# A change to a kernel

A Trainium2 kernel in Tile for eight cores. Each change is traced through the code before it is run; then its result is given, and at the end why.

## The inputs

The reference program's inputs, by name, type and shape, before any split over the cores:

~~~text
x: bfloat16 [2708, 128]
adj: bfloat16 [2708, 2708]
L0_gnn_W: bfloat16 [128, 128]
L0_gnn_b: bfloat16 [128]
L1_gnn_Wq: bfloat16 [1024, 128]
L1_gnn_Wk: bfloat16 [1024, 128]
L1_gnn_Wv: bfloat16 [1024, 128]
L1_gnn_Wo: bfloat16 [128, 1024]
L2_gnn_W_n: bfloat16 [128, 128]
L2_gnn_b_n: bfloat16 [128]
L2_gnn_W_c: bfloat16 [128, 128]
L2_gnn_b_c: bfloat16 [128]
L2_gnn_gamma: bfloat16 [128]
L2_gnn_beta: bfloat16 [128]
L3_gnn_weight: bfloat16 [128, 128]
L3_gnn_bias: bfloat16 [128]
L3_gnn_w1: bfloat16 [128, 256]
L3_gnn_b1: bfloat16 [128]
~~~

## The kernel

This version passes the check below. Parts that the changes do not touch are left out, as marked.

~~~python
from contextlib import ExitStack
import numpy as np
import concourse.bass as bass
import concourse.tile as tile
from concourse import mybir
BF = mybir.dt.bfloat16
F32 = mybir.dt.float32
AF = mybir.ActivationFunctionType
OP = mybir.AluOpType
AX = mybir.AxisListType
PSUM = bass.MemoryType.PSUM
RIGHT = "right"
N, D = 2708, 128
NT = 22
NH = 16
CH = 452
HALF = 3 * CH
NP = 2 * HALF
N0 = [0, N - HALF]
RG = [0, 84, 169, 253]
WIN = 86
GROUPS = [list(range(8))]
TAIL0 = N - 32
GRP = [7] * 16 + [8] * 2
KT = []
for _q, _n in enumerate(GRP):
    KT += [(_q, _h) for _h in range(1 if _n == 7 else 2)]
NK = len(KT)
def subset_tables():
    m = np.zeros((128, NK, 128), np.float32)
    mc = np.zeros((128, NK, 128), np.float32)
    wn = np.zeros((128, NK), np.float32)
    f0 = np.concatenate([[0], np.cumsum(GRP)])
    for kt, (q, h) in enumerate(KT):
        for r in range(128):
            bits = [(r >> b) & 1 for b in range(7)] + ([h] if GRP[q] == 8 else [])
            for b, v in enumerate(bits):
                (m if v else mc)[f0[q] + b, kt, r] = 1.0
            wn[r, kt] = GRP[q] - sum(bits)
    return m, mc, wn
def tw(i):
    return 128 if i < 21 else 20
def cs(k, t):
    return 677 * (k // 2) + 339 * (k % 2) + 113 * t
def cw(k, t):
    return 112 if (k % 2 == 1 and t == 2) else 113
def input_shard_spec():
    return {}
def kernel(tc, ins, outs):
    nc = tc.nc
    out = outs[0]
    x, adj = ins["x"], ins["adj"]
    ident_d = nc.inline_tensor(np.eye(128, dtype=np.float32), name="ident_c")
    mt = np.zeros((8, 128, 4), np.float32)
# ... lines 55 to 62 left out
    m_, mc_, wn_ = subset_tables()
    bft = mybir.dt.np(BF)
    subs_d = nc.inline_tensor(m_.reshape(128, NK * 128).astype(bft), name="subs_c")
    subc_d = nc.inline_tensor(mc_.reshape(128, NK * 128).astype(bft), name="subc_c")
# ... lines 67 to 70 left out
    vd = nc.dram_tensor("vd", [339 * 1024], BF)
    qd = nc.dram_tensor("qd", [8, NH * NP], BF)
    dvec = nc.dram_tensor("dvec", [N], F32)
    ajd = nc.dram_tensor("ajd", [128, NT * 339], BF)
    kd = nc.dram_tensor("kd", [8, NH * N], BF)
    od = nc.dram_tensor("od", [8, NH * N], BF)
    wod = nc.dram_tensor("wod", [8, 128, 128], BF)
    pid = nc.sync.partition_id()
    half = pid & 1
    why = "the core index is below 8"
    own = nc.s_assert_within((pid >> 1) * 677 + half * 339, 0, 2370, skip_runtime_bounds_check_because=why)
    shr = nc.s_assert_within((pid >> 1) * 677 + 338, 0, 2369, skip_runtime_bounds_check_because=why)
    nc.scalar.preload_act_table_set("natural_log_exp_and_others")
    def inv_sqrt_margin(pool, tl, P, T):
        z = pool.tile([P, T], F32, name=f"ism{P}")
        nc.vector.tensor_scalar(out=z[:], in0=tl[:], scalar1=1e-18, scalar2=None, op0=OP.max)
        nc.scalar.activation(out=z[:], in_=z[:], func=AF.Ln)
        nc.scalar.activation(out=z[:], in_=z[:], func=AF.Exp, scale=0.5)
        nz = pool.tile([P, T], F32, name=f"isn{P}")
        nc.vector.tensor_scalar(out=nz[:], in0=tl[:], scalar1=0.0, scalar2=None, op0=OP.is_gt)
        nc.vector.tensor_tensor(out=z[:], in0=z[:], in1=nz[:], op=OP.mult)
        nc.vector.tensor_scalar(out=z[:], in0=z[:], scalar1=1e-8, scalar2=None, op0=OP.add)
        r = pool.tile([P, T], F32, name=f"isr{P}")
        nc.vector.reciprocal(out=r[:], in_=z[:])
        return r
    def load_own(eng, tl, src):
        eng.dma_start(out=tl[:, 0:2, :], in_=src[bass.ds(own, 226), :].rearrange("(t p) d -> p t d", p=113))
        eng.dma_start(out=tl[0:112, 2, :], in_=src[bass.ds(own + 226, 112), :])
        eng.dma_start(out=tl[112:113, 2, :], in_=src[bass.ds(shr, 1), :])
    def layernorm(pool, src, P, T, outt, eps):
        st = pool.tile([P, T, 6], F32, name="ln_st")
        mv = pool.tile([P, T, 2], F32, name="ln_mv")
        rs = pool.tile([P, T], F32, name="ln_rs")
        for t in range(T):
            nc.vector.bn_stats(out=st[:, t, :], in_=src[:, t, :])
            nc.vector.bn_aggr(out=mv[:, t, :], in_=st[:, t, :])
        nc.scalar.activation(out=rs[:], in_=mv[:, :, 1], func=AF.Ln, bias=eps[:P])
        nc.scalar.activation(out=rs[:], in_=rs[:], func=AF.Exp, scale=-0.5)
        for t in range(T):
            nc.vector.tensor_scalar(out=outt[:, t, :], in0=src[:, t, :], scalar1=mv[:, t, 0:1],
                                    scalar2=rs[:, t:t + 1], op0=OP.subtract, op1=OP.mult)
    with tc.tile_pool(name="glob", bufs=1) as G:
        identf = G.tile([128, 128], F32, name="identf")
        ident = G.tile([128, 128], BF, name="ident")
        mk = G.tile([128, 4], F32, name="mk")
        eps = G.tile([128, 1], F32, name="eps")
        x1 = G.tile([113, 3, 128], F32, name="x1")
        nc.sync.dma_start(out=identf[:], in_=ident_d[:])
        nc.sync.dma_start(out=mk[:], in_=mask_d[bass.ds(pid, 1), :, :].rearrange("a p c -> p (a c)"))
        nc.vector.memset(eps[:], 1e-5)
        nc.vector.tensor_copy(out=ident[:], in_=identf[:])
        PCS = [(0, 8), (8, 16), (16, 22)]
        with ExitStack() as AS:
            A = AS.enter_context(tc.tile_pool(name="attn", bufs=1))
            EA = [A.tile([128, b - a, 8, 339], BF, name=f"EA{a}") for a, b in PCS]
            h1T = A.tile([128, 339], BF, name="h1T")
            dg = A.tile([113, 8, 3], F32, name="dg")
            TS = ExitStack()
            T = TS.enter_context(tc.tile_pool(name="prep", bufs=1, side=RIGHT, reuse_waits="tile"))
            PP = TS.enter_context(tc.tile_pool(name="pp", bufs=1, space=PSUM))
            XS = ExitStack()
            BS = ExitStack()
            B = BS.enter_context(tc.tile_pool(name="early", bufs=1, side=RIGHT, reuse_waits="tile"))
            S = XS.enter_context(tc.tile_pool(name="sa", bufs=1, reuse_waits="tile"))
            bank = [PP.tile([128, 512], F32, name=f"bank{i_}") for i_ in range(5)]
            for b_ in bank:
                nc.vector.memset(b_[:], 0.0)
            bi = [0]
            def nbank():
                bi[0] += 1
                return bank[bi[0] % 5]
            def tpt():
                return PP.tile([128, 8, 128], BF, name="tp", tag="tp", bufs=3)
            at = [B.tile([113, N], BF, name=f"at{t}") for t in range(3)]
            for t in range(3):
                if t < 2:
                    nc.sync.dma_start(out=at[t][:], in_=adj[bass.ds(own + 113 * t, 113), :])
                else:
                    nc.sync.dma_start(out=at[t][0:112, :], in_=adj[bass.ds(own + 226, 112), :])
                    nc.sync.dma_start(out=at[t][112:113, :], in_=adj[bass.ds(shr, 1), :])
            xa = B.tile([128, NT, 128], BF, name="xa")
            nc.gpsimd.memset(xa[:, 21, :], 0.0)
            nc.scalar.dma_start(out=xa[:, 0:21, :], in_=x[0:2688, :].rearrange("(t p) d -> p t d", p=128))
            nc.scalar.dma_start(out=xa[0:20, 21, :], in_=x[2688:2708, :])
            W0 = S.tile([128, 128], BF, name="W0")
            nc.scalar.dma_start(out=W0[:], in_=ins["L0_gnn_W"][:, :])
            b0 = S.tile([1, 128], BF, name="b0")
            nc.scalar.dma_start(out=b0[:], in_=ins["L0_gnn_b"][None, :])
            one1 = S.tile([1, 128], BF, name="one1")
            nc.gpsimd.memset(one1[:], 1.0)
            xo = S.tile([113, 3, 128], BF, name="xo")
            load_own(nc.sync, xo, x)
            wo = T.tile([128, 1024], BF, name="wo")
            nc.sync.dma_start(out=wo[:, 0:512], in_=ins["L1_gnn_Wo"][:, bass.ds(half * 512, 512)])
            nc.sync.dma_start(out=wo[:, 512:1024], in_=ins["L1_gnn_Wo"][:, bass.ds(512 - half * 512, 512)])
            zc = T.tile([8, 64], BF, name="zc")
            nc.gpsimd.memset(zc[:], 0.0)
            nc.sync.dma_start(out=qd[:, :].rearrange("h (v r) -> h v r", r=678)[:, :, 677:678], in_=zc[:].unsqueeze(2))
            down = S.tile([113, 3], F32, name="down")
            adjTo = S.tile([128, NT, 339], BF, name="adjTo")
            eo = [S.tile([128, b - a, 339], BF, name=f"eo{a}") for a, b in PCS]
            for t in range(3):
                nc.vector.tensor_reduce(out=down[:, t:t + 1], in_=at[t][:], axis=AX.X, op=OP.add)
            diso = inv_sqrt_margin(S, down, 113, 3)
            ideg = G.tile([113, 3], F32, name="ideg")
            nc.vector.tensor_scalar(out=ideg[:], in0=down[:], scalar1=0.0, scalar2=None, op0=OP.is_equal)
            nc.vector.tensor_tensor(out=ideg[:], in0=ideg[:], in1=down[:], op=OP.add)
            nc.vector.reciprocal(out=ideg[:], in_=ideg[:])
            nc.gpsimd.memset(adjTo[:, 21, :], 0.0)
            for pi, (a, b) in enumerate(PCS):
                for t in range(3):
                    cl = slice(t * 113, (t + 1) * 113)
                    ps = tpt()
                    for m in range(a, b):
                        if m < 21:
                            nc.tensor.transpose(ps[:, m - a, :113], at[t][:, m * 128:m * 128 + 128], ident[0:113, 0:113])
                        else:
                            for c in range(4):
                                nc.tensor.transpose(ps[32 * c:32 * c + 32, m - a, :113], at[t][:, TAIL0:N], ident[0:113, 0:113])
                    if b == 22:
                        nc.tensor.transpose(ps[0:20, 6, :113], at[t][:, 2688:N], ident[0:113, 0:113])
                    nc.scalar.activation(out=eo[pi][:, :, cl], in_=ps[:, 0:b - a, :113], func=AF.Exp, scale=2.0)
                    e_ = min(b, 21)
                    nc.vector.tensor_copy(out=adjTo[:, a:e_, cl], in_=ps[:, 0:e_ - a, :113])
                    if b == 22:
                        nc.vector.tensor_copy(out=adjTo[0:20, 21, cl], in_=ps[0:20, 6, :113])
            with tc.collective(replica_groups=GROUPS, shared_outs=[dg[:]] + [e[:] for e in EA], sems=4) as cc:
                cc.remote_dma_broadcast_einops(dg[:], diso[:], remote_sem=cc.sems[0], repeat="R p f -> S p R f")
                for pi in range(3):
                    cc.remote_dma_broadcast_einops(EA[pi][:], eo[pi][:], remote_sem=cc.sems[pi + 1], repeat="R p m c -> S p m R c")
                cc.wait_inc(cc.sems[0], 16, acquire=[dg[:]])
                for pi in range(3):
                    cc.wait_inc(cc.sems[pi + 1], 16, acquire=[EA[pi][:]])
            nc.sync.dma_start(out=ajd[:, :], in_=adjTo[:].rearrange("p m c -> p (m c)"))
            h0T = B.tile([128, NT, 128], BF, name="h0T")
            layernorm(S, xa, 128, NT, xa, eps)
            for a in range(0, NT, 8):
                b = min(a + 8, NT)
                ps = tpt()
                for m in range(a, b):
                    nc.tensor.transpose(ps[:, m - a, :], xa[:, m, :], ident[:])
                nc.vector.tensor_scalar(out=h0T[:, a:b, :], in0=ps[:, 0:b - a, :], scalar1=0.0, scalar2=None, op0=OP.max)
            dis = S.tile([128, NT], F32, name="dis")
            nc.gpsimd.memset(dis[:], 1.0)
            dvv = dvec[:].rearrange("(u r) -> u r", u=4)
            dgv = dg[:].rearrange("p (u s) t -> p u s t", s=2)
            for s in range(2):
                for t in range(3):
                    w = cw(s, t)
                    c0 = 339 * s + 113 * t
                    (nc.sync, nc.scalar)[s].dma_start(out=dvv[:, c0:c0 + w].rearrange("u p -> p u"), in_=dgv[0:w, :, s, t])
            nc.sync.dma_start(out=dis[:, 0:21], in_=dvec[0:2688].rearrange("(t p) -> p t", p=128))
            nc.scalar.dma_start(out=dis[0:20, 21:22], in_=dvec[2688:2708].unsqueeze(1))
            wT = []
            for i_, nm in enumerate(("L1_gnn_Wv", "L1_gnn_Wk", "L1_gnn_Wq")):
                wl = T.tile([128, 8, 128], BF, name="wl", tag="wl", bufs=2)
                nc.sync.dma_start(out=wl[:, 0:4, :], in_=ins[nm][bass.ds(half * 512, 512), :].rearrange("(b p) d -> p b d", p=128))
                nc.sync.dma_start(out=wl[:, 4:8, :], in_=ins[nm][bass.ds(512 - half * 512, 512), :].rearrange("(b p) d -> p b d", p=128))
                ps = tpt()
                for b in range(8):
                    nc.tensor.transpose(ps[:, b, :], wl[:, b, :], ident[:])
                w = T.tile([128, 1024], BF, name=f"wT{i_}")
                nc.scalar.copy(out=w[:].rearrange("p (b c) -> p b c", b=8), in_=ps[:])
                wT.append(w)
            fcs = xa
            for a in range(0, NT, 4):
                b = min(a + 4, NT)
                ps = nbank()[:].rearrange("p (a c) -> p a c", c=128)
                for m in range(a, b):
                    nc.tensor.matmul(ps[:, m - a, :], lhsT=h0T[:, m, :], rhs=W0[:], start=True, stop=False)
                    nc.tensor.matmul(ps[:, m - a, :], lhsT=one1[:, :], rhs=b0[:], start=False, stop=True)
                nc.vector.tensor_tensor(out=fcs[:, a:b, :], in0=ps[:, 0:b - a, :],
                                        in1=dis[:, a:b].unsqueeze(2).to_broadcast([128, b - a, 128]), op=OP.mult)
            for t in range(3):
                ps = nbank()
                for m in range(NT):
                    mw = tw(m)
                    nc.tensor.matmul(ps[:113, 0:128], lhsT=adjTo[:mw, m, t * 113:(t + 1) * 113], rhs=fcs[:mw, m, :],
                                     start=m == 0, stop=m == NT - 1)
                nc.vector.scalar_tensor_tensor(out=x1[:, t, :], in0=ps[:113, 0:128], scalar=diso[:, t:t + 1], in1=xo[:, t, :],
                                               op0=OP.mult, op1=OP.add)
            h1 = S.tile([113, 3, 128], BF, name="h1")
            layernorm(T, x1, 113, 3, h1, eps)
            ps = tpt()
            for t in range(3):
                nc.tensor.transpose(ps[:, t, 0:113], h1[:, t, :], ident[0:113, 0:113])
            nc.vector.tensor_scalar(out=h1T[:].rearrange("p (t c) -> p t c", t=3), in0=ps[:, 0:3, 0:113],
                                    scalar1=0.0, scalar2=None, op0=OP.max)
            hA = T.tile([128, 339], BF, name="hA")
            hB = T.tile([128, 339], BF, name="hB")
            nc.gpsimd.memset(hB[:], 0.0)
            nc.vector.tensor_scalar(out=hA[:], in0=h1T[:], scalar1=mk[:, 1:2], scalar2=None, op0=OP.mult)
            nc.vector.scalar_tensor_tensor(out=hA[:, 1:339], in0=h1T[:, 0:338], scalar=mk[:, 0:1], in1=hA[:, 1:339],
# ... lines 264 to 270 left out
            T2 = T2S.enter_context(tc.tile_pool(name="prep2", bufs=1, side=RIGHT, reuse_waits="tile"))
            vn = T2.tile([113, 3, 1024], BF, name="vn")
            for t in range(3):
                for s in range(2):
# ... lines 275 to 277 left out
                    if s:
                        nc.scalar.copy(out=vn[:, t, s * 512:(s + 1) * 512], in_=ps[:113, :])
                    else:
                        nc.vector.tensor_copy(out=vn[:, t, s * 512:(s + 1) * 512], in_=ps[:113, :])
            nc.sync.dma_start(out=vd[:].rearrange("(t p c) -> p t c", t=3, p=113), in_=vn[:])
            for i_, wp in ((0, wT[1]), (1, wT[2])):
                dst = T2.tile([128, WIN * 128], BF, name="qk", tag="qk")
                dv = dst[:].rearrange("p (r c) -> p c r", c=128)
                for i, c0 in enumerate(range(0, 128, 5)):
                    n = min(5, 128 - c0)
                    ps = nbank()
                    for c in range(c0, c0 + n):
                        for g in range(4):
                            nc.tensor.matmul(ps[32 * g:32 * g + 8, (c - c0) * WIN:(c - c0 + 1) * WIN],
                                             lhsT=wp[:, c * 8:c * 8 + 8], rhs=hX[c // 64][:, RG[g]:RG[g] + WIN],
                                             start=True, stop=True)
                    src = ps[:, 0:n * WIN].rearrange("p (c r) -> p c r", r=WIN)
                    if i % 2:
                        nc.scalar.copy(out=dv[:, c0:c0 + n, :], in_=src)
                    else:
                        nc.vector.tensor_copy(out=dv[:, c0:c0 + n, :], in_=src)
                for g in range(4):
                    lo = 4 * g * N - RG[g] * 128
                    eng = nc.sync if g % 2 else nc.scalar
                    if i_ == 0:
                        eng.dma_start(out=kd[:, 4 * g * N:4 * (g + 1) * N], in_=dst[32 * g:32 * g + 8, lo:lo + 4 * N])
                    else:
                        eng.dma_start(out=qd[:, 4 * g * NP:4 * (g + 1) * NP].rearrange("h (v r) -> h v r", r=678)[:, :, 0:677],
                                      in_=dst[32 * g:32 * g + 8, lo:lo + 4 * N].rearrange("h (v r) -> h v r", r=677))
            XS.close()
            Q = AS.enter_context(tc.tile_pool(name="qkv", bufs=1, reuse_waits="tile"))
            va = Q.tile([128, NH, 21, 16], BF, name="va")
            vt = Q.tile([128, 4, 16], BF, name="vt")
            kts = Q.tile([128, 4, 4, 32], BF, name="kts")
            ks = [Q.tile([128, N], BF, name=f"ks{a}") for a in range(4)]
            qss = [Q.tile([96, NP], BF, name=f"qs{i_}") for i_ in range(2)]
            tlf = Q.tile([128, 16], F32, name="tlf")
            nc.vector.memset(kts[:], 0.0)
            nc.vector.memset(ks[0][:], 0.0)
            nc.gpsimd.memset(va[:, 0:4], 1.0)
            nc.gpsimd.memset(va[:, 4:16], 1.0)
            for a in range(1, 4):
                nc.gpsimd.memset(ks[a][:], 0.0)
            nc.sync.dma_start(out=tlf[:], in_=tail_d[:, :])
            nc.vector.tensor_copy(out=vt[:], in_=tlf[:].unsqueeze(1).to_broadcast([128, 4, 16]))
            def load_qs(b):
                for c in range(3):
                    nc.sync.dma_start(out=qss[b % 2][32 * c:32 * c + 32, :],
                                      in_=qd[:, 4 * b * NP:4 * (b + 1) * NP].rearrange("h (a n) -> a h n", a=4))
            def load_ks(b, a):
                o = (4 * b + a) * N
                for c in range(3):
                    nc.sync.dma_start(out=ks[a][32 * c + 8 * a:32 * c + 8 * a + 8, :], in_=kd[:, o:o + N])
            def load_va(hh):
                o = hh * N * 8
                nc.sync.dma_start(out=va[:, hh, :, 0:8], in_=vd[o:o + 21504].rearrange("(m p h) -> p m h", p=128, h=8))
            load_ks(0, 0)
            load_qs(0)
            load_va(0)
            for a in range(4):
                for c in range(3):
                    nc.sync.dma_start(out=kts[32 * c + 8 * a:32 * c + 8 * a + 8, :, a, :],
                                      in_=kd[:, :].rearrange("h (b a n) -> a h b n", b=4, a=4)[a, :, :, TAIL0:N])
                nc.sync.dma_start(out=vt[32 * a + 12:32 * a + 32, :, 0:8],
                                  in_=vd[0:NH * N * 8].rearrange("(b a z) -> a b z", b=4, a=4)[a, :, 21504:21664].rearrange("b (p h) -> p b h", h=8))
            for hh in range(1, NH):
                load_va(hh)
            for b in range(16):
                ps = tpt()
                for c in range(8):
                    cc_ = b * 8 + c
                    nc.tensor.transpose(ps[0:8, c, :], wo[:, cc_ * 8:cc_ * 8 + 8], ident[:])
                wob = T.tile([8, 8, 128], BF, name="wob", tag="wob")
                nc.vector.tensor_copy(out=wob[:], in_=ps[0:8, :, :])
                nc.sync.dma_start(out=wod[:, b * 8:(b + 1) * 8, :], in_=wob[:])
            T2S.close()
            TS.close()
            with tc.tile_pool(name="pe", bufs=4, side=RIGHT) as EP, tc.tile_pool(name="po", bufs=2, side=RIGHT) as OPL, \
                    tc.tile_pool(name="ps", bufs=2, space=PSUM) as PS, tc.tile_pool(name="pacc", bufs=1, space=PSUM) as PC:
                accs = []
                for i in range(2):
                    a_ = PC.tile([128, 339], F32, name=f"acc{i}")
                    nc.vector.memset(a_[:], 1.0)
                    accs.append(a_)
                it = 0
                def score(lhs, b, hf, m, pool, tag, a2s):
                    qs = qss[b % 2]
                    ps = PS.tile([128, 3, 512], F32, name="sc", tag="sc")
                    for c in range(3):
                        n0 = HALF * hf + c * CH
                        if a2s:
                            for a2 in range(4):
                                nc.tensor.matmul(ps[32 * a2:32 * a2 + 32, c, 0:CH], lhsT=kts[32 * c:32 * c + 32, b, a2, :],
                                                 rhs=qs[32 * c:32 * c + 32, n0:n0 + CH], start=True, stop=True)
                        else:
                            nc.tensor.matmul(ps[:, c, 0:CH], lhsT=lhs[32 * c:32 * c + 32, m * 128:m * 128 + 128],
                                             rhs=qs[32 * c:32 * c + 32, n0:n0 + CH], start=True, stop=True)
                    e = pool.tile([128, HALF], BF, name="e", tag=tag)
                    nc.scalar.activation(out=e[:].rearrange("p (c n) -> p c n", c=3), in_=ps[:, :, 0:CH],
                                         func=AF.Exp, scale=128 ** -0.5)
                    nc.vector.tensor_tensor(out=e[:], in0=e[:],
                                            in1=EA[m // 8][:, m % 8, 4 * hf:4 * hf + 4, :].rearrange("p k c -> p (k c)"), op=OP.mult)
                    return e
                for b in range(4):
                    if b:
                        load_qs(b)
                    pts = [None, None]
                    for a in range(4):
# ... lines 386 to 388 left out
                        for hf in range(2):
                            acc = accs[it % 2]
                            it += 1
                            for m in range(21):
                                e = score(ks[a], b, hf, m, EP, "e", False)
                                for j in range(4):
                                    nc.tensor.matmul(acc[32 * j:32 * j + 16, :], lhsT=va[:, hh, m, :],
                                                     rhs=e[:, 339 * j:339 * j + 339], start=m == 0, stop=False)
                            if a == 0:
# ... lines 398 to 401 left out
                            rec = OPL.tile([128, 339], F32, name="rec", tag="rec")
                            nc.vector.reciprocal(out=rec[:], in_=acc[:])
                            nc.vector.stream_shuffle(out=rec[:], in_=rec[:], mask=[8] * 32)
                            on = OPL.tile([128, 339], BF, name="on", tag="on")
# ... lines 406 to 409 left out
        with tc.tile_pool(name="post", bufs=1) as S, ExitStack() as es:
            def load_t(nm, cols, pool, eng=nc.scalar):
                w = S.tile([128, cols], BF, name="w_" + nm)
                nc.sync.dma_start(out=w[:], in_=ins[nm][:, :])
                wt = S.tile([128, cols // 128, 128], BF, name="wt_" + nm)
                for b in range(cols // 128):
                    ps = pool.tile([128, 128], BF, name="tw", tag="tw")
                    nc.tensor.transpose(ps[:], w[:, b * 128:(b + 1) * 128], ident[:])
                    nc.vector.tensor_copy(out=wt[:, b, :], in_=ps[:])
                return wt
            def load_col(nm):
                v = S.tile([128, 1], BF, name="v_" + nm)
                nc.sync.dma_start(out=v[:], in_=ins[nm][:].unsqueeze(1))
                vf = S.tile([128, 1], F32, name="f_" + nm)
                nc.vector.tensor_copy(out=vf[:], in_=v[:])
                return vf
            adjTo = S.tile([128, NT, 339], BF, name="adjTo")
            nc.sync.dma_start(out=adjTo[:].rearrange("p m c -> p (m c)"), in_=ajd[:, :])
            mine = S.tile([128, 384], BF, name="mine")
            nc.gpsimd.memset(mine[:], 0.0)
            xm = S.tile([113, 3, 128], F32, name="xm")
            nc.vector.tensor_copy(out=xm[:, 0:2, :], in_=x1[:, 0:2, :])
            nc.vector.tensor_scalar(out=xm[:, 2, :], in0=x1[:, 2, :], scalar1=mk[0:113, 2:3], scalar2=None, op0=OP.mult)
            with tc.tile_pool(name="op", bufs=1) as OS, tc.tile_pool(name="opp", bufs=1, space=PSUM) as PO:
                OT = OS.tile([128, WIN * 128], BF, name="OT")
                WT = OS.tile([128, 128, 128], BF, name="WT")
                nc.vector.memset(OT[:], 0.0)
                for g in range(4):
                    lo = 4 * g * N - RG[g] * 128
                    nc.sync.dma_start(out=WT[32 * g:32 * g + 8, :, :], in_=wod[:, :, :])
                    nc.sync.dma_start(out=OT[32 * g:32 * g + 8, lo:lo + 4 * N], in_=od[:, 4 * g * N:4 * (g + 1) * N])
                ov = OT[:].rearrange("p (r c) -> p r c", c=128)
                yA = OS.tile([128, 340], F32, name="yA")
                yB = OS.tile([128, 340], F32, name="yB")
                nc.vector.memset(yA[:], 0.0)
                nc.vector.memset(yB[:], 0.0)
                for s, yy in ((0, yA), (1, yB)):
                    pg = [PO.tile([128, WIN], F32, name=f"pg{g}", tag=f"pg{g}") for g in range(4)]
# ... lines 448 to 453 left out
                yT = OS.tile([128, 339], F32, name="yT")
# ... lines 455 to 457 left out
                for t in range(3):
                    ps = PO.tile([113, 128], F32, name="yt", tag="yt")
                    nc.tensor.transpose(ps[:], yT[:, t * 113:(t + 1) * 113], identf[:])
                    nc.vector.tensor_tensor(out=mine[0:113, t * 128:(t + 1) * 128], in0=ps[:], in1=xm[:, t, :], op=OP.add)
            def allgather(dst, src):
                with tc.collective(replica_groups=GROUPS, shared_outs=[dst[:]], sems=1) as cc:
                    (recv,) = cc.sems
                    cc.remote_dma_broadcast_einops(dst[:], src[:], remote_sem=recv, repeat="R p f -> S p R f")
                    cc.wait_inc(recv, 16, acquire=[dst[:]])
            VU = es.enter_context(tc.tile_pool(name="vu", bufs=1))
            x3s = S.tile([113, 24, 128], F32, name="x3s")
            h3 = S.tile([128, NT, 128], BF, name="h3")
            h3T = S.tile([128, NT * 128], BF, name="h3T")
            h3o = S.tile([128, 339], BF, name="h3o")
            h3d = nc.dram_tensor("h3d", [128, N], BF)
            U = VU.tile([128, NK, 339], BF, name="U")
            Un = VU.tile([128, NK, 339], BF, name="Un")
            ub = S.tile([128, NK], F32, name="ub")
            wn = S.tile([128, NK], F32, name="wn")
            nc.sync.dma_start(out=wn[:], in_=wn_d[:, :])
            nc.vector.memset(x3s[:], 0.0)
            with tc.tile_pool(name="l2", bufs=1) as L, tc.tile_pool(name="l2p", bufs=2, space=PSUM) as PT:
                adjc = L.tile([113, 24, 339], BF, name="adjc")
                for k in range(8):
                    for t in range(3):
                        w = cw(k, t)
                        r0 = cs(k, t)
                        nc.sync.dma_start(out=adjc[0:w, 3 * k + t, 0:338], in_=adj[r0:r0 + w, bass.ds(own, 338)])
                        nc.sync.dma_start(out=adjc[0:w, 3 * k + t, 338:339], in_=adj[r0:r0 + w, bass.ds(shr, 1)])
                h2 = L.tile([113, 24, 128], BF, name="h2")
                gT = L.tile([128, 339], BF, name="gT")
                gall = L.tile([128, 8, 339], BF, name="gall")
                h2T = L.tile([128, N], BF, name="h2T")
                x2T = L.tile([128, N], BF, name="x2T")
                hp = L.tile([128, N], F32, name="hp")
                zall = L.tile([128, 8, 384], BF, name="zall")
# ... lines 494 to 500 left out
                agg = L.tile([113, 3, 128], BF, name="agg")
                aggT = L.tile([128, 339], BF, name="aggT")
                WnT = load_t("L2_gnn_W_n", 128, PT)
                WcT = load_t("L2_gnn_W_c", 128, PT)
                for t in range(3):
                    ps = PT.tile([113, 128], F32, name="ag", tag="mm")
                    for kt in range(24):
                        w = cw(kt // 3, kt % 3)
                        nc.tensor.matmul(ps[:], lhsT=adjc[0:w, kt, t * 113:(t + 1) * 113], rhs=h2[0:w, kt, :],
                                         start=kt == 0, stop=kt == 23)
                    nc.vector.tensor_scalar(out=agg[:, t, :], in0=ps[:], scalar1=ideg[:, t:t + 1], scalar2=None, op0=OP.mult)
                    pt = PT.tile([128, 128], BF, name="tw", tag="tw")
                    nc.tensor.transpose(pt[:, 0:113], agg[:, t, :], ident[0:113, 0:113])
                    nc.vector.tensor_copy(out=aggT[:, t * 113:(t + 1) * 113], in_=pt[:, 0:113])
                ps = PT.tile([128, 512], F32, name="mm", tag="mm")
# ... lines 516 to 518 left out
                for kt in range(24):
                    w, c0 = cw(kt // 3, kt % 3), cs(kt // 3, kt % 3)
                    pt = PT.tile([128, 2, 128], BF, name="t2", tag="t2")
                    nc.tensor.transpose(pt[:, 0, 0:w], h2[0:w, kt, :], ident[0:w, 0:w])
                    nc.tensor.transpose(pt[:, 1, 0:w], zt[0:w, kt, :], ident[0:w, 0:w])
                    nc.vector.tensor_copy(out=h2T[:, c0:c0 + w], in_=pt[:, 0, 0:w])
                    nc.scalar.copy(out=x2T[:, c0:c0 + w], in_=pt[:, 1, 0:w])
                bsum = L.tile([128, 1], F32, name="bsum")
                bn_, bc_ = load_col("L2_gnn_b_n"), load_col("L2_gnn_b_c")
                gam, bet = load_col("L2_gnn_gamma"), load_col("L2_gnn_beta")
                nc.vector.tensor_tensor(out=bsum[:], in0=bn_[:], in1=bc_[:], op=OP.add)
                st = L.tile([128, 8, 6], F32, name="st")
                mv = L.tile([128, 2], F32, name="mv")
                for k in range(8):
                    w, c0 = 339 - k % 2, cs(k, 0)
                    ps = PT.tile([128, 512], F32, name="mm", tag="mm")
                    nc.tensor.matmul(ps[:, 0:w], lhsT=WcT[:, 0, :], rhs=h2T[:, c0:c0 + w], start=True, stop=True)
                    nc.vector.scalar_tensor_tensor(out=hp[:, c0:c0 + w], in0=ps[:, 0:w], scalar=bsum[:], in1=gall[:, k, 0:w],
                                                   op0=OP.add, op1=OP.add)
                    nc.vector.bn_stats(out=st[:, k, :], in_=hp[:, c0:c0 + w])
                nc.vector.bn_aggr(out=mv[:], in_=st[:])
                rs = L.tile([128, 1], F32, name="rs")
                sh = L.tile([128, 1], F32, name="sh")
# ... lines 542 to 548 left out
                x3 = L.tile([128, NT, 128], F32, name="x3")
                nc.vector.memset(x3[:, 21, :], 0.0)
                for a in range(0, NT, 4):
                    b = min(a + 4, NT)
                    ps = PT.tile([128, 4, 128], F32, name="t3", tag="mm")
# ... lines 554 to 562 left out
                for a in range(0, NT, 8):
                    b = min(a + 8, NT)
                    pt = PT.tile([128, 8, 128], BF, name="t2", tag="t2")
# ... lines 566 to 571 left out
                for kt in range(24):
                    w, c0 = cw(kt // 3, kt % 3), cs(kt // 3, kt % 3)
                    pt = PT.tile([128, 128], F32, name="t3", tag="mm")
                    nc.tensor.transpose(pt[0:w, :], hp[:, c0:c0 + w], identf[:])
                    nc.vector.tensor_copy(out=x3s[0:w, kt, :], in_=pt[0:w, :])
                w1 = L.tile([128, 256], BF, name="w1")
                nc.sync.dma_start(out=w1[:], in_=ins["L3_gnn_w1"][:, :])
                b1 = L.tile([128, 1], BF, name="b1")
                nc.sync.dma_start(out=b1[:], in_=ins["L3_gnn_b1"][:].unsqueeze(1))
                sub = [L.tile([128, NK * 128], BF, name=f"sub{i}") for i in range(2)]
                nc.sync.dma_start(out=sub[0][:], in_=subs_d[:, :])
                nc.sync.dma_start(out=sub[1][:], in_=subc_d[:, :])
                mw_ = [(VU, L)[i].tile([128, NK * 128], BF, name=f"mw{i}") for i in range(2)]
                for i in range(2):
                    for c0 in range(0, NK * 128, 512):
                        ps = PT.tile([128, 512], F32, name="mm", tag="mm")
                        nc.tensor.matmul(ps[:], lhsT=w1[:, i * 128:(i + 1) * 128], rhs=sub[i][:, c0:c0 + 512], start=True, stop=True)
                        nc.vector.tensor_copy(out=mw_[i][:, c0:c0 + 512], in_=ps[:])
                ps = PT.tile([128, 512], F32, name="mm", tag="mm")
# ... lines 591 to 593 left out
                for kt in range(NK):
                    ps = PT.tile([128, 512], F32, name="mm", tag="mm")
# ... lines 596 to 598 left out
            V = es.enter_context(tc.tile_pool(name="vv", bufs=1)).tile([128, NK, N], BF, name="V")
            with tc.tile_pool(name="vp", bufs=2, space=PSUM) as PV:
                for kt in range(NK):
                    for hf in range(2):
                        ps = PV.tile([128, 3, 512], F32, name="vps", tag="vps")
# ... lines 604 to 609 left out
            w3 = S.tile([128, 128], BF, name="w3")
            nc.sync.dma_start(out=w3[:], in_=ins["L3_gnn_weight"][:, :])
            b3 = S.tile([1, 128], BF, name="b3")
            nc.sync.dma_start(out=b3[:], in_=ins["L3_gnn_bias"][None, :])
            one3 = S.tile([1, 128], BF, name="one3")
            nc.vector.memset(one3[:], 1.0)
            inc = S.tile([128, 384], F32, name="inc")
# ... lines 617 to 620 left out
            with tc.tile_pool(name="l3", bufs=3) as L, tc.tile_pool(name="l3d", bufs=2, space=PSUM) as PD, \
                    tc.tile_pool(name="l3n", bufs=2, space=PSUM) as PN, tc.tile_pool(name="l3s", bufs=1, space=PSUM) as PS:
                sup = PS.tile([128, 339], F32, name="sup")
                for jt in range(NT):
                    jw = tw(jt)
                    j0 = jt * 128
                    S_ = PS.tile([128, 339], F32, name="S_", tag="S_")
                    for qp in range(9):
                        dps = PD.tile([128, 2, 512], F32, name="dps", tag="dps")
                        nps = []
                        for s_ in range(2):
                            ks_ = kof[2 * qp + s_]
                            n_ = PN.tile([128, 339], F32, name="nps", tag="nps")
# ... lines 634 to 640 left out
                        ln = L.tile([128, 2, 339], F32, name="ln", tag="ln", bufs=2)
                        nc.scalar.activation(out=ln[:jw], in_=dps[:jw, :, 0:339], func=AF.Ln)
                        r_ = L.tile([128, 2, 339], BF, name="r_", tag="r_")
                        nc.scalar.activation(out=r_[:jw], in_=ln[:jw], func=AF.Exp, scale=-1.0)
                        for s_ in range(2):
                            R = L.tile([128, 339], BF, name="R", tag="R")
# ... lines 647 to 649 left out
                    wt = L.tile([128, 339], BF, name="wt", tag="wt")
                    nc.vector.tensor_tensor(out=wt[:jw], in0=S_[:jw, :], in1=adjTo[:jw, jt, :], op=OP.mult)
                    nc.tensor.matmul(sup[:], lhsT=h3[:jw, jt, :], rhs=wt[:jw, :], start=jt == 0, stop=jt == NT - 1)
                sT = L.tile([128, 339], BF, name="sT")
                nc.vector.tensor_copy(out=sT[:], in_=sup[:])
                for t in range(3):
                    su = PS.tile([113, 128], F32, name="su", tag="S_")
# ... lines 657 to 660 left out
            FP = es.enter_context(tc.tile_pool(name="fin", bufs=1))
            iall = FP.tile([128, 8, 384], F32, name="iall")
            allgather(iall, inc)
            res = FP.tile([113, 24, 128], BF, name="res")
# ... lines 665 to 673 left out
~~~

## The check

Each version is built for the chip and then run in the instruction-level simulator with its race detector on. The run must end, and the outputs must be finite and agree with the reference within bounds. A version can fail by a data race, a semaphore race, a deadlock, NaN or inf, wrong values, a read of memory that it has not written, or a refusal by the build. The simulator fills memory that was never written with NaN and refuses most reads of bytes that still belong to an earlier tile. Tile gives a tile its slot at its first write; tiles of one tag take their slots in the order in which the code first writes them, while other ready work may be reordered; a deadlock over slots is found when the kernel is built.

## Change 1, to the kernel above

~~~diff
--- before.py
+++ after.py
@@ -141,6 +141,10 @@
                 return bank[bi[0] % 5]
             def tpt():
                 return PP.tile([128, 8, 128], BF, name="tp", tag="tp", bufs=3)
+            eo = [S.tile([128, b - a, 339], BF, name=f"eo{a}") for a, b in PCS[:2]]
+            adjTo = S.tile([128, NT, 339], BF, name="adjTo")
+            wo = S.tile([128, 1024], BF, name="wo")
+            junk = S.tile([113, N], BF, name="junk")
             at = [B.tile([113, N], BF, name=f"at{t}") for t in range(3)]
             for t in range(3):
                 if t < 2:
@@ -148,6 +152,8 @@
                 else:
                     nc.sync.dma_start(out=at[t][0:112, :], in_=adj[bass.ds(own + 226, 112), :])
                     nc.sync.dma_start(out=at[t][112:113, :], in_=adj[bass.ds(shr, 1), :])
+            nc.sync.dma_start(out=wo[:, 0:512], in_=ins["L1_gnn_Wo"][:, bass.ds(half * 512, 512)])
+            nc.sync.dma_start(out=wo[:, 512:1024], in_=ins["L1_gnn_Wo"][:, bass.ds(512 - half * 512, 512)])
             xa = B.tile([128, NT, 128], BF, name="xa")
             nc.gpsimd.memset(xa[:, 21, :], 0.0)
             nc.scalar.dma_start(out=xa[:, 0:21, :], in_=x[0:2688, :].rearrange("(t p) d -> p t d", p=128))
@@ -160,18 +166,37 @@
             nc.gpsimd.memset(one1[:], 1.0)
             xo = S.tile([113, 3, 128], BF, name="xo")
             load_own(nc.sync, xo, x)
-            wo = T.tile([128, 1024], BF, name="wo")
-            nc.sync.dma_start(out=wo[:, 0:512], in_=ins["L1_gnn_Wo"][:, bass.ds(half * 512, 512)])
-            nc.sync.dma_start(out=wo[:, 512:1024], in_=ins["L1_gnn_Wo"][:, bass.ds(512 - half * 512, 512)])
             zc = T.tile([8, 64], BF, name="zc")
             nc.gpsimd.memset(zc[:], 0.0)
             nc.sync.dma_start(out=qd[:, :].rearrange("h (v r) -> h v r", r=678)[:, :, 677:678], in_=zc[:].unsqueeze(2))
             down = S.tile([113, 3], F32, name="down")
-            adjTo = S.tile([128, NT, 339], BF, name="adjTo")
-            eo = [S.tile([128, b - a, 339], BF, name=f"eo{a}") for a, b in PCS]
-            for t in range(3):
+            eo.append(S.tile([128, 6, 339], BF, name="eo2"))
+            nc.scalar.activation(out=junk[:], in_=at[1][:], func=AF.Identity, accum_out=down[:, 1:2])
+            for t in (0, 2):
                 nc.vector.tensor_reduce(out=down[:, t:t + 1], in_=at[t][:], axis=AX.X, op=OP.add)
             diso = inv_sqrt_margin(S, down, 113, 3)
+            SYNC = mybir.DependencyInfo(mybir.DependencyClass.Sync, mybir.DependencyReason.DATA)
+            with tc.collective(replica_groups=GROUPS, shared_outs=[dg[:]], sems=1) as cc:
+                cc.remote_dma_broadcast_einops(dg[:], diso[:], remote_sem=cc.sems[0], repeat="R p f -> S p R f")
+                cc.wait_inc(cc.sems[0], 16, acquire=[dg[:]])
+            dis = S.tile([128, NT], F32, name="dis")
+            nc.gpsimd.memset(dis[:], 1.0)
+            dvv = dvec[:].rearrange("(u r) -> u r", u=4)
+            dgv = dg[:].rearrange("p (u s) t -> p u s t", s=2)
+            for s in range(2):
+                for t in range(3):
+                    w = cw(s, t)
+                    c0 = 339 * s + 113 * t
+                    (nc.sync, nc.scalar)[s].dma_start(out=dvv[:, c0:c0 + w].rearrange("u p -> p u"), in_=dgv[0:w, :, s, t])
+            ld = nc.sync.dma_start(out=dis[:, 0:21], in_=dvec[0:2688].rearrange("(t p) -> p t", p=128))
+            nc.scalar.dma_start(out=dis[0:20, 21:22], in_=dvec[2688:2708].unsqueeze(1))
+            def send_ea(ps_, after):
+                with tc.collective(replica_groups=GROUPS, shared_outs=[EA[p_][:] for p_ in ps_], sems=len(ps_)) as cc:
+                    for i_, p_ in enumerate(ps_):
+                        cc.remote_dma_broadcast_einops(EA[p_][:], eo[p_][:], remote_sem=cc.sems[i_], repeat="R p m c -> S p m R c")
+                        tc.add_manual_dep(cc.last_trigger.ins, after.name, SYNC)
+                    for i_, p_ in enumerate(ps_):
+                        cc.wait_inc(cc.sems[i_], 16, acquire=[EA[p_][:]])
             ideg = G.tile([113, 3], F32, name="ideg")
             nc.vector.tensor_scalar(out=ideg[:], in0=down[:], scalar1=0.0, scalar2=None, op0=OP.is_equal)
             nc.vector.tensor_tensor(out=ideg[:], in0=ideg[:], in1=down[:], op=OP.add)
@@ -194,14 +219,16 @@
                     nc.vector.tensor_copy(out=adjTo[:, a:e_, cl], in_=ps[:, 0:e_ - a, :113])
                     if b == 22:
                         nc.vector.tensor_copy(out=adjTo[0:20, 21, cl], in_=ps[0:20, 6, :113])
-            with tc.collective(replica_groups=GROUPS, shared_outs=[dg[:]] + [e[:] for e in EA], sems=4) as cc:
-                cc.remote_dma_broadcast_einops(dg[:], diso[:], remote_sem=cc.sems[0], repeat="R p f -> S p R f")
-                for pi in range(3):
-                    cc.remote_dma_broadcast_einops(EA[pi][:], eo[pi][:], remote_sem=cc.sems[pi + 1], repeat="R p m c -> S p m R c")
-                cc.wait_inc(cc.sems[0], 16, acquire=[dg[:]])
-                for pi in range(3):
-                    cc.wait_inc(cc.sems[pi + 1], 16, acquire=[EA[pi][:]])
             nc.sync.dma_start(out=ajd[:, :], in_=adjTo[:].rearrange("p m c -> p (m c)"))
+            send_ea((0, 1), ld.ins)
+            for b in range(16):
+                ps = tpt()
+                for c in range(8):
+                    cc_ = b * 8 + c
+                    nc.tensor.transpose(ps[0:8, c, :], wo[:, cc_ * 8:cc_ * 8 + 8], ident[:])
+                wob = S.tile([8, 8, 128], BF, name="wob", tag="wob", bufs=2)
+                (nc.vector.tensor_copy if b % 3 else nc.scalar.copy)(out=wob[:], in_=ps[0:8, :, :])
+                nc.scalar.dma_start(out=wod[:, b * 8:(b + 1) * 8, :], in_=wob[:])
             h0T = B.tile([128, NT, 128], BF, name="h0T")
             layernorm(S, xa, 128, NT, xa, eps)
             for a in range(0, NT, 8):
@@ -210,17 +237,6 @@
                 for m in range(a, b):
                     nc.tensor.transpose(ps[:, m - a, :], xa[:, m, :], ident[:])
                 nc.vector.tensor_scalar(out=h0T[:, a:b, :], in0=ps[:, 0:b - a, :], scalar1=0.0, scalar2=None, op0=OP.max)
-            dis = S.tile([128, NT], F32, name="dis")
-            nc.gpsimd.memset(dis[:], 1.0)
-            dvv = dvec[:].rearrange("(u r) -> u r", u=4)
-            dgv = dg[:].rearrange("p (u s) t -> p u s t", s=2)
-            for s in range(2):
-                for t in range(3):
-                    w = cw(s, t)
-                    c0 = 339 * s + 113 * t
-                    (nc.sync, nc.scalar)[s].dma_start(out=dvv[:, c0:c0 + w].rearrange("u p -> p u"), in_=dgv[0:w, :, s, t])
-            nc.sync.dma_start(out=dis[:, 0:21], in_=dvec[0:2688].rearrange("(t p) -> p t", p=128))
-            nc.scalar.dma_start(out=dis[0:20, 21:22], in_=dvec[2688:2708].unsqueeze(1))
             wT = []
             for i_, nm in enumerate(("L1_gnn_Wv", "L1_gnn_Wk", "L1_gnn_Wq")):
                 wl = T.tile([128, 8, 128], BF, name="wl", tag="wl", bufs=2)
@@ -309,21 +325,22 @@
             va = Q.tile([128, NH, 21, 16], BF, name="va")
             vt = Q.tile([128, 4, 16], BF, name="vt")
             kts = Q.tile([128, 4, 4, 32], BF, name="kts")
-            ks = [Q.tile([128, N], BF, name=f"ks{a}") for a in range(4)]
+            tlf = Q.tile([128, 16], F32, name="tlf")
+            ks = [Q.tile([128, N], BF, name="ks0")]
             qss = [Q.tile([96, NP], BF, name=f"qs{i_}") for i_ in range(2)]
-            tlf = Q.tile([128, 16], F32, name="tlf")
+            ks += [Q.tile([128, N], BF, name=f"ks{a}") for a in range(1, 4)]
             nc.vector.memset(kts[:], 0.0)
             nc.vector.memset(ks[0][:], 0.0)
-            nc.gpsimd.memset(va[:, 0:4], 1.0)
-            nc.gpsimd.memset(va[:, 4:16], 1.0)
+            nc.vector.memset(va[:], 1.0)
             for a in range(1, 4):
                 nc.gpsimd.memset(ks[a][:], 0.0)
             nc.sync.dma_start(out=tlf[:], in_=tail_d[:, :])
             nc.vector.tensor_copy(out=vt[:], in_=tlf[:].unsqueeze(1).to_broadcast([128, 4, 16]))
             def load_qs(b):
                 for c in range(3):
-                    nc.sync.dma_start(out=qss[b % 2][32 * c:32 * c + 32, :],
+                    ld_ = nc.sync.dma_start(out=qss[b % 2][32 * c:32 * c + 32, :],
                                       in_=qd[:, 4 * b * NP:4 * (b + 1) * NP].rearrange("h (a n) -> a h n", a=4))
+                return ld_
             def load_ks(b, a):
                 o = (4 * b + a) * N
                 for c in range(3):
@@ -332,8 +349,9 @@
                 o = hh * N * 8
                 nc.sync.dma_start(out=va[:, hh, :, 0:8], in_=vd[o:o + 21504].rearrange("(m p h) -> p m h", p=128, h=8))
             load_ks(0, 0)
-            load_qs(0)
+            ld = load_qs(0)
             load_va(0)
+            send_ea((2,), ld.ins)
             for a in range(4):
                 for c in range(3):
                     nc.sync.dma_start(out=kts[32 * c + 8 * a:32 * c + 8 * a + 8, :, a, :],
@@ -342,14 +360,6 @@
                                   in_=vd[0:NH * N * 8].rearrange("(b a z) -> a b z", b=4, a=4)[a, :, 21504:21664].rearrange("b (p h) -> p b h", h=8))
             for hh in range(1, NH):
                 load_va(hh)
-            for b in range(16):
-                ps = tpt()
-                for c in range(8):
-                    cc_ = b * 8 + c
-                    nc.tensor.transpose(ps[0:8, c, :], wo[:, cc_ * 8:cc_ * 8 + 8], ident[:])
-                wob = T.tile([8, 8, 128], BF, name="wob", tag="wob")
-                nc.vector.tensor_copy(out=wob[:], in_=ps[0:8, :, :])
-                nc.sync.dma_start(out=wod[:, b * 8:(b + 1) * 8, :], in_=wob[:])
             T2S.close()
             TS.close()
             with tc.tile_pool(name="pe", bufs=4, side=RIGHT) as EP, tc.tile_pool(name="po", bufs=2, side=RIGHT) as OPL, \
~~~

### Trace

**Step 1. Hunks in order.**
- Hunk 1 creates `eo0`, `eo1`, `adjTo`, `wo` and a new `junk` first in pool `S`.
- Hunk 2 moves the two `wo` loads behind the `at` loads.
- Hunk 3 removes `wo` from `T` and creates `eo2` after `down`. Column 1 of `down` now comes from ScalarE with `accum_out`. The `dg` gather becomes its own collective with 1 semaphore, the `dis` round trip moves up, and `send_ea` is defined.
- Hunk 4 replaces the four-semaphore collective by `send_ea((0, 1), ld.ins)`. It moves the `wob` loop up, with `wob` in `S`, `bufs=2`, copies on two engines and stores on the scalar queue.
- Hunk 5 removes the old `dis` block.
- Hunk 6 reorders the `Q` tiles (`tlf`, `ks0`, `qs0`, `qs1`, `ks1..3`) and moves the `va` memset to VectorE. `load_qs` now returns its last DMA.
- Hunk 7 adds `send_ea((2,), ld.ins)` after `load_va(0)`.
- Hunk 8 removes the old `wob` loop.

**Step 2. Does every column of `down` have a writer?** `accum_out=down[:, 1:2]` writes column 1, and `for t in (0, 2)` writes the other two. The input `at[1]` is [113, 2708] bf16 in SBUF, `junk` has the same shape, and the accumulator target is fp32 [113, 1]. The Trainium skill's ScalarE pages give the activation an accumulator output that sums the fp32 results along the free dimension, and say that identity is filler in every table set. The values are adjacency row sums, so both engines give the same kind of sum. `inv_sqrt_margin` reads `down` afterwards.

**Step 3. The `dg` gather and `dis`.** `diso` is written before the collective reads it. `cc.wait_inc(cc.sems[0], 16, acquire=[dg[:]])` precedes the six DMAs that read `dgv`. Those write `dvec`; for s=0, t=0 the columns are 0..112, and for s=1, t=2 they are 565..676 with w=112. Together they cover 677 columns × 4 rows = 2708. The `dis` loads follow, after the memset to 1.0. `fcs` still reads `dis` under the same name, so nothing is unwritten there.

**Step 4. The first send.** `ld` is the DMA into `dis[:, 0:21]`. Each trigger gets an edge by `tc.add_manual_dep(cc.last_trigger.ins, after.name, SYNC)`. Could that edge run backwards and close a cycle? An added edge runs from the dependent instruction to the one it follows, so the trigger waits for the load. The load needs the `dg` gather, which needs no EA data. All eight cores run the collectives in one order: `dg`, EA 0 and 1, EA 2. No cross-core cycle appears. Semaphore counts are 16 per piece with one semaphore each, as before. Whether the `reason` argument may be omitted cannot be seen in the printed lines.

**Step 5. `eo` shapes.** `PCS[:2]` gives 8 and 8 rows, and `eo2` has 6 = 22 − 16. The activation writes `eo[pi][:, :, cl]` from `ps[:, 0:b - a, :113]`, for pi=2 from six rows. Over three values of t the columns 0..338 are filled, so every byte sent is written.

**Step 6. The `wob` loop.** Trip b=0 takes a `tp` slot, writes `ps[0:8, c, :]` eight times, copies on ScalarE (0 % 3 is 0) and stores on the scalar queue. Trip 1 copies on VectorE into the second `wob` slot. Trip 2 takes the first slot again once its store is done. Trip 15 ends on ScalarE. Each transpose reads `wo` columns up to 15·64 + 7·8 + 8 = 1024, which two DMAs have filled. A copy reads only the eight partitions written. No later tile is needed to free an earlier one, so `tp` with three slots keeps moving. `WT` reads `wod` later through a tracked DRAM tensor.

**Step 7. Space at the widest point, in bytes per partition, 32-byte padding.**
- `G`: 512+256+32+32+1536+32 = 2400.
- `A`: 43392+43392+32544+704+96 = 120128.
- `S`: `eo0` and `eo1` 10880, `adjTo` 14944 (to 25824), `wo` 2048 (27872), `junk` 5440 (33312), `W0`, `b0`, `one1` 768 (34080), `xo` 768 (34848), `down` 32 (34880), `eo2` 4096 (38976). Then the margin tiles 96, `dis` 96, `wob` 4096, layernorm 832 and `h1` 768 end at 44864.
- `T`: 128+4096+6144+160+1408 = 11936. `T2`: 6144+22016 = 28160.

The sum is 207488. The Trainium skill's SBUF page leaves about 208 KiB after the descriptor scratch. The slack is about 5,300 bytes, provided that lines 264 to 270, which are left out, add no large tile.

**Step 8. Is `eo2` still alive when the last send reads it?** `XS.close()` ends pool `S`, `Q` opens over the same bytes, and `send_ea((2,), ld.ins)` comes later in the code. Which `Q` tile lies over 34880..38976? The `Q` offsets are `va` 0..10752, `vt` to 10880, `kts` to 11904, `tlf` to 11968, `ks0` to 17408, `qs0` to 22848, `qs1` to 28288, `ks1` to 33728, `ks2` to 39168, `ks3` to 44608. So `eo2` lies under `ks2` alone.

**Step 9. Does that overlap make a loop of waits?** The `ks2` memset must wait for the release of `eo2`, and a release depends on all accessors of its tile, the send included. The send waits for `ld`, the third DMA of `load_qs(0)`, into `qs0` at 17408..22848. Those bytes lay under `adjTo`, whose readers are the `ajd` store and the layer-0 matmuls; none needs `ks2`. `load_ks(0, 0)` and `load_va(0)` touch `ks0` and `va`, over `eo0`, `eo1` and `adjTo`. Under the old order `qs0` would have begun at 33664 (or 33728 with `tlf` ahead) and covered `eo2`, closing load → release → send → load. The reordering removes that cycle.

**Step 10. The GpSimd queue.** The code writes the memset of `ks[2]` before the send. If the trigger also sits on GpSimd, a strict code order would block it. The scheduler may reorder ready work, and the memset is not ready until the release, while the send can become ready. `ks1..3` carry different tags, so no tag order pins them. `va` has moved to VectorE, so `load_va(0)` does not depend on that queue.

**Step 11. A read of stale `eo2` bytes.** This would need the release to be taken at `XS.close()` without the later reader. Releases are generated after tracing with all accessors, which argues against it; a check that forbids use of a tile from a closed pool cannot be seen.

**Step 12. Readers of EA.** `score` reads `EA[m // 8]`; piece 2 first matters at m=16, and `acquire=[EA[p_][:]]` orders it. Pieces 0 and 1 are acquired earlier. Lines 386 to 388 are left out; they probably load later `ks` tiles, and nothing printed depends on them before the send.

**Step 13. Weighing.** No certain fault was found. The riskiest access is the send of `eo2` after its pool is closed. It is closed by the `Q` order that puts only `ks2` over it, with the `ks2` write waiting on the release. The forecast is a pass. The leading alternative is a slot deadlock around `ks2`, followed by a stale read.

Verdict before the run: it passes the check (chance of passing: 66 in 100).

### Result

The version deadlocked.

~~~text
concourse.bass_interp.DeadlockException: Deadlock detected!
Core 0, ins I-1904, BassTilePoolBoundary (release boundary of pool sa) from kernel.py::323 deadlocked waiting for instruction I-1935, InstRemoteDMABroadcastHostgenTriggerAnt from kernel.py::196 to complete in instruction I-1904
Core 0, ins I-1904, BassTilePoolBoundary (release boundary of pool sa) from kernel.py::323 deadlocked waiting for instruction I-15207, BassTileRelease from test.py::544 to start in instruction I-1904
Core 0, ins I-1905, BassTilePoolBoundary (alloc boundary of pool qkv) from kernel.py::324 deadlocked waiting for instruction I-1904, BassTilePoolBoundary (release boundary of pool sa) from kernel.py::323 to start in instruction I-1905
Core 0, ins I-1918, InstMemset from kernel.py::332 deadlocked waiting for instruction I-1905, BassTilePoolBoundary (alloc boundary of pool qkv) from kernel.py::324 to complete in instruction I-1918
Core 0, ins I-1919, InstMemset from kernel.py::333 deadlocked waiting for instruction I-1905, BassTilePoolBoundary (alloc boundary of pool qkv) from kernel.py::324 to complete in instruction I-1919
Core 0, ins I-1920, InstMemset from kernel.py::334 deadlocked waiting for instruction I-1905, BassTilePoolBoundary (alloc boundary of pool qkv) from kernel.py::324 to complete in instruction I-1920
Core 0, ins I-1921, InstMemset from kernel.py::336 deadlocked waiting for instruction I-1905, BassTilePoolBoundary (alloc boundary of pool qkv) from kernel.py::324 to complete in instruction I-1921
Core 0, ins I-1922, InstMemset from kernel.py::336 deadlocked waiting for instruction I-1905, BassTilePoolBoundary (alloc boundary of pool qkv) from kernel.py::324 to complete in instruction I-1922
Core 0, ins I-1923, InstMemset from /opt
~~~

## Trying a fix

The message says that the release boundary of pool `sa`, I-1904, waits for trigger I-1935; the `qkv` allocation boundary I-1905 waits for I-1904, and the memsets of the `Q` tiles wait for I-1905. The trigger is `send_ea((2,), ld.ins)`. It reads `eo2`, a tile of `S`, after `XS.close()`, and its manual edge waits for the last DMA of `load_qs(0)` into `qs0`, a `Q` tile behind I-1905. The loop is boundary, trigger, load, boundary. Which `Q` tile covers `eo2` is irrelevant, so the reordering cannot cut it. The repair must keep `eo2` in a pool still open at the send, outside the bytes given to `Q`. `T` closes only afterwards and has just lost `wo` and `wob`. No other `S` tile is used after `XS.close()` in the printed lines.

~~~diff
--- before.py
+++ after.py
@@ -171,5 +171,5 @@
             nc.sync.dma_start(out=qd[:, :].rearrange("h (v r) -> h v r", r=678)[:, :, 677:678], in_=zc[:].unsqueeze(2))
             down = S.tile([113, 3], F32, name="down")
-            eo.append(S.tile([128, 6, 339], BF, name="eo2"))
+            eo.append(T.tile([128, 6, 339], BF, name="eo2"))
             nc.scalar.activation(out=junk[:], in_=at[1][:], func=AF.Identity, accum_out=down[:, 1:2])
             for t in (0, 2):
~~~

The release of `sa` no longer includes the last send, so `Q` opens, `qs0` loads, the send runs, and `T` closes after it. `T` grows by 4096 bytes to 16032; with `G`, `A`, `Q` and `T2` the total is 211328, the same as in the passing version, where `wo` and `wob` took those 4096 bytes. The remaining risk is a second fault hidden so far, in the split collectives, their semaphores or the manual edges. Chance of passing: 82 in 100.

The patched version passed the check.

The run confirms the place of `eo2`: the loop is gone and no second fault shows in the check, though the patched version was not run on a chip. The patch cures the fault for the check, and the closing of `T` now waits for the last send. It gives up no part of the change. An open pool is not the only possible repair, as "must" above says: sending the piece ahead of `XS.close()` without the edge to `load_qs(0)` would also break the loop, but would give up the late send. By the printed lines pool `A` should serve as well, since it stays open even longer; that was not run.

## Why change 1 failed

The rule that decides comes from the message: a closed pool's boundary waits as one unit for late accessors, and the first writes of the pool that takes over wait for that boundary, in spite of `reuse_waits="tile"`. The rest of the loop, from the trigger over its manual edge to the load into `qs0` and back to the boundary, is read from the code; the printed message breaks off before it. Before the change all three pieces were sent ahead of `XS.close()`, and no send was tied to a load into a `Q` tile.

On a chip. The build stops while the instructions are being ordered, so no program exists and nothing reaches a chip.

The trace in hindsight. Step 9 went wrong. It asked the right question, but answered it by bytes: "The reordering removes that cycle". It assumed that a `Q` tile waits only for the `S` tiles beneath it. The offsets recount correctly, yet even the memsets of `kts`, `ks[0]` and `va`, none of which lies over `eo2`, are held by the boundary.

Step 10 repeats the error: the send cannot "become ready" while its load stands behind the boundary. Step 13 then called the `Q` order the closing line. Step 8 set up the byte argument without asking what `XS.close()` itself waits for.

The printed order showed the risk: `XS.close()`, the `Q` pool, `ld = load_qs(0)`, then a send that reads an `S` tile and is made to follow that load. Step 11 looked at the late read only as a stale read. Step 13's alternative named a slot deadlock around `ks2`, the right kind of failure but too narrow a place. The patched version left the `Q` order as it was and moved only `eo2`.

To carry over. When a change moves a tile's reader past the close of its pool and also makes that reader wait for a write into the pool that takes over the space, treat the pool boundary as one wait; disjoint byte ranges of the single tiles do not break the loop.
